# A change to a kernel

A Trainium2 kernel in Tile for eight cores. Each change is traced through the code before it is run; then its result is given, and at the end why.

## The inputs

From the reference program:

~~~python
kernel_name = 'mk_flamingo_gated_d1_seqx_r4_268c7f'
~~~

The reference program's inputs, by name, type and shape, before any split over the cores:

~~~text
x: bfloat16 [32, 128, 512]
ctx_2048: bfloat16 [32, 128, 512]
g_xattn: bfloat16 [1]
g_ffn: bfloat16 [1]
L0_xattn_q_w: bfloat16 [512, 512]
L0_xattn_q_b: bfloat16 [512]
L0_xattn_k_w: bfloat16 [512, 512]
L0_xattn_k_b: bfloat16 [512]
L0_xattn_v_w: bfloat16 [512, 512]
L0_xattn_v_b: bfloat16 [512]
L0_xattn_k_img_w: bfloat16 [512, 512]
L0_xattn_k_img_b: bfloat16 [512]
L0_xattn_v_img_w: bfloat16 [512, 512]
L0_xattn_v_img_b: bfloat16 [512]
L0_xattn_o_w: bfloat16 [512, 512]
L0_xattn_o_b: bfloat16 [512]
L0_xattn_norm_q_w: bfloat16 [512]
L0_xattn_norm_k_w: bfloat16 [512]
L0_xattn_norm_k_img_w: bfloat16 [512]
L0_ffn_gate_w: bfloat16 [512, 8]
L0_ffn_up_w: bfloat16 [512, 2048]
L0_ffn_down_w: bfloat16 [2048, 512]
L0_ffn_expert_weight: bfloat16 [512, 512]
L0_ffn_ln_gamma: bfloat16 [512]
L0_ffn_ln_beta: bfloat16 [512]
~~~

## The kernel

This version passes the check below. Lines that stand in the diff are not repeated here, as marked.

~~~python
import concourse.bass as bass
import concourse.tile as tile
from concourse import mybir
from concourse.libnrt import (
    PhysicalAddress,
    get_dma_mask_from_physical,
    logical_to_physical_core_id,
)
from concourse.masks import make_identity
BF = mybir.dt.bfloat16
F32 = mybir.dt.float32
# ... lines 12 to 17 stand in the diff
KC = 4
INTER = 2048
NI = INTER // P
def input_shard_spec():
    c8 = ("core_a", "core_b", "hbm")
    return {"x": (c8, None, None), "ctx_2048": (c8, None, None)}
def kernel(tc: tile.TileContext, ins: dict, outs: list) -> None:
    nc = tc.nc
    out = outs[0]
# ... lines 27 to 37 stand in the diff
        ctx_s = wk.tile([P, NB, D], BF, name="ctx_s", tag="raw", bufs=4)
        x_s = cst.tile([P, NB, D], BF, name="x_s")
        wk_s = wk.tile([P, KC, D], BF, name="wk_s", tag="raw", bufs=4)
        wq_s = wk.tile([P, KC, D], BF, name="wq_s", tag="raw", bufs=4)
        wv_s = wk.tile([P, KC, D], BF, name="wv_s", tag="raw", bufs=4)
        wo_s = wk.tile([P, KC, D], BF, name="wo_s", tag="raw", bufs=4)
        we_s = cst.tile([P, KC, D], BF, name="we_s")
        up_s = cst.tile([P, KC, INTER], BF, name="up_s")
        dn_s = cst.tile([P, NI, D], BF, name="dn_s")
        gw_s = cst.tile([P, KC, 8], BF, name="gw_s")
        vec = cst.tile([20, P], BF, name="vec")
        bo_row = cst.tile([1, D], BF, name="bo_row")
        gam_b = cst.tile([P, D], BF, name="gam_b")
        bet_b = cst.tile([P, D], BF, name="bet_b")
# ... lines 52 to 77 stand in the diff
        sp.dma_start(out=gw_s[:], in_=wview(ins["L0_ffn_gate_w"]))
        sp.dma_start(out=we_s[:], in_=wview(ins["L0_ffn_expert_weight"]))
        dnv = wview(ins["L0_ffn_down_w"])
        for h in range(2):
            sp.dma_start(out=dn_s[:, 8 * h : 8 * h + 8], in_=dnv[:, 8 * h : 8 * h + 8])
        onesms = cst.tile([P, P], BF, name="onesms")
        dve.memset(onesms[:], 1.0 / D)
        ones32 = cst.tile([P, 32], BF, name="ones32")
        dve.memset(ones32[:], 1.0)
        ones_row = cst.tile([1, P], BF, name="ones_row")
        dve.memset(ones_row[:], 1.0)
        eps5 = cst.tile([P, 1], F32, name="eps5")
        dve.memset(eps5[:], 1e-5)
        eps6 = cst.tile([P, 1], F32, name="eps6")
# ... lines 92 to 146 stand in the diff
        def rsqrt(o, i, eps, tag):
# ... lines 148 to 330 stand in the diff
                )
# ... lines 332 to 343 stand in the diff
                    tgt = PhysicalAddress.from_phys(phys[0])
                    if rank == 0:
                        if b == 0:
                            cc.wait_entry_barrier(synchronizes=[])
                        inc = sum(bin(get_dma_mask_from_physical(phys[r], phys[0])).count("1") for r in range(1, 8))
                        cc.wait_inc(cc.sems[b], inc, acquire=[recv[:, b]])
                        sp.dma_start(out=outv[:, b, 0, :], in_=fin[:, b, :])
                        sp.dma_start(out=outv[:, b, 1:8, :], in_=recv[:, b])
                    else:
                        mask = get_dma_mask_from_physical(phys[rank], phys[0])
                        cc.remote_dma(
                            recv[:, b, rank - 1, :], fin[:, b, :], remote_sem=cc.sems[b],
                            dma_engine_mask=mask, pid=tgt.pnc, routing_id=tgt.rid,
                        )
~~~

## The check

Each version is built for the chip and then run in the instruction-level simulator with its race detector on. The run must end, and the outputs must be finite and agree with the reference within bounds. A version can fail by a data race, a semaphore race, a deadlock, NaN or inf, wrong values, a read of memory that it has not written, or a refusal by the build. The simulator fills memory that was never written with NaN and refuses most reads of bytes that still belong to an earlier tile. Tile gives a tile its slot at its first write; tiles of one tag take their slots in the order in which the code first writes them, while other ready work may be reordered; a deadlock over slots is found when the kernel is built. The race detector takes semaphore waits and drains, with what follows from them, as order. Queue order serves between TensorE's matmuls and transposes, except in the row-tile case below; on another engine it does not order a compute instruction's write after an earlier compute instruction's read, whatever the distance. It also counts as data races, when nothing orders them, two engines on one PSUM bank and 32-partition quadrant, reads included; two matmuls from different row tiles of one tiling mode into one bank and quadrant; and two Pool instructions in which different Q7 cores both read or both write the same 16 partitions, the cores being counted from each operand's start partition. A wait on an engine's compute instruction covers its earlier compute instructions. Most reads of SBUF or PSUM bytes last written under another tensor's name are refused, padding included.

## Change 1, to the kernel above

~~~diff
--- before.py
+++ after.py
@@ -12,6 +12,7 @@
 ACT = mybir.ActivationFunctionType
 ALU = mybir.AluOpType
 AX = mybir.AxisListType
+ENG = mybir.EngineType
 P = 128
 D = 512
 NB = 4
@@ -27,11 +28,13 @@
     pe, act, dve, pool, sp = nc.tensor, nc.scalar, nc.vector, nc.gpsimd, nc.sync
     with tc.tile_pool(name="const", bufs=1) as cst, tc.tile_pool(
         name="work", bufs=2
-    ) as wk, tc.tile_pool(name="psum", bufs=2, space=bass.MemoryType.PSUM) as pp:
-        def ps(name, tag="m"):
+    ) as wk, tc.tile_pool(name="psum", bufs=1, space=bass.MemoryType.PSUM) as pp:
+        def ps(name, tag):
             return pp.tile([P, 512], F32, tag=tag, name=name)
-        def psb(name, tag="t"):
+        def psb(name, tag):
             return pp.tile([P, 1024], BF, tag=tag, name=name)
+        def ps2(name, tag):
+            return pp.tile([P, 2, 512], F32, tag=tag, name=name)
         act.preload_act_table_set("natural_log_exp_and_others")
         ident = cst.tile([P, P], BF, name="ident")
         make_identity(nc, ident[:])
@@ -52,26 +55,33 @@
         g_b = cst.tile([P, 2], BF, name="g_b")
         def wview(w):
             return w[:, :].rearrange("(k p) c -> p k c", p=P)
-        xv = ins["x"][:, :, :].rearrange("b p c -> p b c")
-        cxv = ins["ctx_2048"][:, :, :].rearrange("b p c -> p b c")
-        sp.dma_start(out=ctx_s[:, 0:2], in_=cxv[:, 0:2])
-        act.dma_start(out=wk_s[:, 0:2], in_=wview(ins["L0_xattn_k_img_w"])[:, 0:2])
-        sp.dma_start(out=ctx_s[:, 2:4], in_=cxv[:, 2:4])
-        act.dma_start(out=wk_s[:, 2:4], in_=wview(ins["L0_xattn_k_img_w"])[:, 2:4])
-        for i, n in enumerate(["q_b", "k_img_b", "norm_q_w", "norm_k_img_w", "v_img_b"]):
-            (sp, act)[i % 2].dma_start(
+        def ldvec(q, i, n):
+            q.dma_start(
                 out=vec[4 * i : 4 * i + 4, :],
                 in_=ins["L0_xattn_" + n][:].rearrange("(k p) -> k p", p=P),
             )
-        sp.dma_start(out=x_s[:], in_=xv)
-        act.dma_start(out=wq_s[:], in_=wview(ins["L0_xattn_q_w"]))
-        pool.dma_start(out=g_b[:, 0:1], in_=ins["g_xattn"][:].partition_broadcast(P))
-        pool.dma_start(out=g_b[:, 1:2], in_=ins["g_ffn"][:].partition_broadcast(P))
+        xv = ins["x"][:, :, :].rearrange("b p c -> p b c")
+        cxv = ins["ctx_2048"][:, :, :].rearrange("b p c -> p b c")
+        wkv = wview(ins["L0_xattn_k_img_w"])
+        sp.dma_start(out=ctx_s[:, 0:2], in_=cxv[:, 0:2])
+        act.dma_start(out=wk_s[:, 0:2], in_=wkv[:, 0:2])
+        sp.dma_start(out=ctx_s[:, 2:4], in_=cxv[:, 2:4])
+        act.dma_start(out=wk_s[:, 2:4], in_=wkv[:, 2:4])
+        ldvec(sp, 0, "q_b")
+        ldvec(act, 1, "k_img_b")
+        ldvec(sp, 2, "norm_q_w")
+        ldvec(act, 3, "norm_k_img_w")
+        ldvec(sp, 4, "v_img_b")
+        sp.dma_start(out=x_s[:, 0:2], in_=xv[:, 0:2])
+        sp.dma_start(out=x_s[:, 2:4], in_=xv[:, 2:4])
+        sp.dma_start(out=wq_s[:], in_=wview(ins["L0_xattn_q_w"]))
+        sp.dma_start(out=g_b[:, 0:1], in_=ins["g_xattn"][:].partition_broadcast(P))
+        sp.dma_start(out=g_b[:, 1:2], in_=ins["g_ffn"][:].partition_broadcast(P))
         sp.dma_start(out=wv_s[:], in_=wview(ins["L0_xattn_v_img_w"]))
         sp.dma_start(out=bo_row[:], in_=ins["L0_xattn_o_b"][:].unsqueeze(0))
         sp.dma_start(out=wo_s[:], in_=wview(ins["L0_xattn_o_w"]))
-        pool.dma_start(out=gam_b[:], in_=ins["L0_ffn_ln_gamma"][:].partition_broadcast(P))
-        pool.dma_start(out=bet_b[:], in_=ins["L0_ffn_ln_beta"][:].partition_broadcast(P))
+        sp.dma_start(out=gam_b[:], in_=ins["L0_ffn_ln_gamma"][:].partition_broadcast(P))
+        sp.dma_start(out=bet_b[:], in_=ins["L0_ffn_ln_beta"][:].partition_broadcast(P))
         upv = ins["L0_ffn_up_w"][:, :].rearrange("(k p) i -> p k i", p=P)
         for h in range(2):
             sp.dma_start(out=up_s[:, 2 * h : 2 * h + 2], in_=upv[:, 2 * h : 2 * h + 2])
@@ -92,55 +102,38 @@
         dve.memset(eps6[:], 1e-6)
         selc = cst.tile([P, 4], F32, name="selc")
         dve.tensor_reduce(
-            out=selc[:],
-            in_=ident[:].rearrange("p (j t) -> p t j", t=32)[:, 0:4, :],
-            axis=AX.X,
-            op=ALU.add,
+            out=selc[:], in_=ident[:].rearrange("p (j t) -> p t j", t=32)[:, 0:4, :], axis=AX.X, op=ALU.add
         )
         sel = cst.tile([P, 4, P], BF, name="sel")
         for g in range(4):
             dve.tensor_copy(out=sel[:, g, :], in_=selc[:, g : g + 1].to_broadcast([P, P]))
         mneg = [cst.tile([P, 4, 32], BF, name=f"mneg{b}") for b in range(NB)]
         for b in range(NB):
-            pool.memset(mneg[b][:], 0.0)
+            dve.memset(mneg[b][:], 0.0)
         tg = cst.tile([P, 2], F32, name="tg")
         tge = cst.tile([P, 2], F32, name="tge")
-        act.activation(out=tge[:], in_=g_b[:], func=ACT.Exp, scale=2.0)
-        dve.tensor_scalar(out=tge[:], in0=tge[:], scalar1=1.0, scalar2=None, op0=ALU.add)
-        dve.reciprocal(out=tge[:], in_=tge[:])
-        dve.tensor_scalar(out=tg[:], in0=tge[:], scalar1=-2.0, scalar2=1.0, op0=ALU.mult, op1=ALU.add)
         cv = cst.tile([P, 20], F32, name="cv")
-        pvec = psb("pvec")
-        pe.transpose(out=pvec[:, 0:20], in_=vec[:], identity=ident[0:20, 0:20])
-        dve.tensor_copy(out=cv[:], in_=pvec[:, 0:20])
         bq, bk, nq, nk, bv = (cv[:, 4 * i : 4 * i + 4] for i in range(5))
         wprod = cst.tile([P, 4], F32, name="wprod")
-        dve.scalar_tensor_tensor(out=wprod[:], in0=nq, scalar=float(32 ** -0.5), in1=nk, op0=ALU.mult, op1=ALU.mult)
         wbk = cst.tile([P, 4], F32, name="wbk")
-        dve.tensor_tensor(out=wbk[:], in0=wprod[:], in1=bk, op=ALU.mult)
         bvrep = cst.tile([P, KC, P], BF, name="bvrep")
-        for k in range(KC):
-            dve.tensor_copy(out=bvrep[:, k, :], in_=bv[:, k : k + 1].to_broadcast([P, P]))
-        cp_flip = [0]
-        def evac(o, i):
-            cp_flip[0] ^= 1
-            if cp_flip[0]:
-                dve.tensor_copy(out=o, in_=i)
+        def evac(eng, o, i):
+            if eng is act:
+                act.copy(out=o, in_=i)
             else:
-                act.copy(out=o, in_=i)
-        def transpose_all(dst, src):
-            for k2 in range(2):
-                t = psb("tp")
-                for kk in range(2):
-                    for r in range(4):
-                        k = 2 * k2 + kk
-                        pe.transpose(
-                            out=t[:, kk * 512 + r * P : kk * 512 + (r + 1) * P],
-                            in_=src[:, r, k * P : (k + 1) * P],
-                            identity=ident[:],
-                        )
-                evac(dst[:, 2 * k2 : 2 * k2 + 2, :], t[:].rearrange("p (a b) -> p a b", a=2))
-        def layernorm_stats(src, mv, rstd):
+                eng.tensor_copy(out=o, in_=i)
+        def TR(dst, src, k2, tag, eng):
+            t = psb("tp", tag)
+            for kk in range(2):
+                for r in range(4):
+                    k = 2 * k2 + kk
+                    pe.transpose(
+                        out=t[:, kk * 512 + r * P : kk * 512 + (r + 1) * P],
+                        in_=src[:, r, k * P : (k + 1) * P],
+                        identity=ident[:],
+                    )
+            evac(eng, dst[:, 2 * k2 : 2 * k2 + 2, :], t[:].rearrange("p (a b) -> p a b", a=2))
+        def stats(src, mv):
             st = wk.tile([P, 6], F32, name="bnst", tag="bnst", bufs=4)
             dve.bn_stats(out=st[:], in_=src)
             dve.bn_aggr(out=mv, in_=st[:])
@@ -148,183 +141,274 @@
             t = wk.tile(list(i.shape), F32, name="lnt", tag=tag, bufs=1)
             act.activation(out=t[:], in_=i, func=ACT.Ln, bias=eps)
             act.activation(out=o, in_=t[:], func=ACT.Exp, scale=-0.5)
-        ctxT = wk.tile([P, KC, D], BF, name="ctxT", tag="T", bufs=4)
-        transpose_all(ctxT, ctx_s)
-        wkT = wk.tile([P, KC, D], BF, name="wkT", tag="T", bufs=4)
-        transpose_all(wkT, wk_s)
-        def qk_proj(wT, rhsT, bias, ev_scale, ev_bias, dstT, nm):
-            pre = wk.tile([P, 4, D], BF, name=nm + "pre", tag="qkpre", bufs=1)
-            pms = ps(nm + "ms", "st")
-            for ob in range(4):
-                pq = ps(nm + "p")
+        def wkt(name):
+            return wk.tile([P, KC, D], BF, name=name, tag="T", bufs=4)
+        ctxT, wkT, xnT, wqT = wkt("ctxT"), wkt("wkT"), wkt("xnT"), wkt("wqT")
+        kT = cst.tile([P, 4, D], BF, name="kT")
+        qT = cst.tile([P, 4, D], BF, name="qT")
+        class Proj:
+            def __init__(self, nm, wT, rhsT, bias, ev_scale, ev_bias, dstT, mstag):
+                self.nm, self.wT, self.rhsT, self.bias = nm, wT, rhsT, bias
+                self.ev_scale, self.ev_bias, self.dstT, self.mstag = ev_scale, ev_bias, dstT, mstag
+                self.pre = wk.tile([P, 4, D], BF, name=nm + "pre", tag="qkpre", bufs=1)
+                self.sq = {}
+                self.bank = {}
+            def mm(self, ob):
+                if ob % 2 == 0:
+                    self.bank[ob // 2] = ps2(self.nm + "p", ("s", "st")[ob // 2])
+                pq = self.bank[ob // 2][:, ob % 2, :]
                 for k in range(KC):
                     pe.matmul(
-                        pq[:], wT[:, k, ob * P : (ob + 1) * P], rhsT[:, k, :],
+                        pq, self.wT[:, k, ob * P : (ob + 1) * P], self.rhsT[:, k, :],
                         start=(k == 0), stop=(k == KC - 1),
                     )
-                sq = wk.tile([P, D], BF, name=nm + "sq", tag="qksq", bufs=3)
-                act.activation(out=sq[:], in_=pq[:], func=ACT.Square, bias=bias[:, ob : ob + 1])
-                if ev_scale is None:
-                    dve.tensor_scalar(
-                        out=pre[:, ob, :], in0=pq[:], scalar1=ev_bias[:, ob : ob + 1], scalar2=None, op0=ALU.add
+                sq = self.sq[ob] = wk.tile([P, D], BF, name=self.nm + "sq", tag="qksq", bufs=3)
+                act.activation(out=sq[:], in_=pq, func=ACT.Square, bias=self.bias[:, ob : ob + 1])
+                if self.ev_scale is None:
+                    act.activation(
+                        out=self.pre[:, ob, :], in_=pq, func=ACT.Identity, bias=self.ev_bias[:, ob : ob + 1]
                     )
                 else:
-                    dve.tensor_scalar(
-                        out=pre[:, ob, :], in0=pq[:], scalar1=ev_scale[:, ob : ob + 1],
-                        scalar2=ev_bias[:, ob : ob + 1], op0=ALU.mult, op1=ALU.add,
+                    act.activation(
+                        out=self.pre[:, ob, :], in_=pq, func=ACT.Identity, bias=self.ev_bias[:, ob : ob + 1],
+                        scale=self.ev_scale[:, ob : ob + 1],
                     )
-                pe.matmul(pms[:], onesms[:], sq[:], start=(ob == 0), stop=(ob == 3))
-            r = wk.tile([P, D], BF, name=nm + "r", tag="qkr")
-            rsqrt(r[:], pms[:], eps6[:], "lnqk")
+            def ms(self, ob):
+                if ob == 0:
+                    self.pms = ps(self.nm + "ms", self.mstag)
+                pe.matmul(self.pms[:], onesms[:], self.sq[ob][:], start=(ob == 0), stop=(ob == 3))
+            def fin(self):
+                self.r = wk.tile([P, D], BF, name=self.nm + "r", tag="qkr")
+                rsqrt(self.r[:], self.pms[:], eps6[:], "lnqk")
+            def mul(self, ob):
+                dve.tensor_tensor(out=self.dstT[:, ob, :], in0=self.pre[:, ob, :], in1=self.r[:], op=ALU.mult)
+        with tc.manual_schedule(engines={ENG.PE, ENG.DVE, ENG.Activation}):
+            TR(ctxT, ctx_s, 0, "t", dve)
+            TR(ctxT, ctx_s, 1, "po", act)
+            TR(wkT, wk_s, 0, "ps", dve)
+            TR(wkT, wk_s, 1, "m", act)
+            pvec = psb("pvec", "t")
+            pe.transpose(out=pvec[:, 0:20], in_=vec[:], identity=ident[0:20, 0:20])
+            dve.tensor_copy(out=cv[:], in_=pvec[:, 0:20])
+            dve.scalar_tensor_tensor(
+                out=wprod[:], in0=nq, scalar=float(32 ** -0.5), in1=nk, op0=ALU.mult, op1=ALU.mult
+            )
+            dve.tensor_tensor(out=wbk[:], in0=wprod[:], in1=bk, op=ALU.mult)
+            mv1 = cst.tile([P, NB, 2], F32, name="mv1")
+            rs1 = cst.tile([P, NB], F32, name="rs1")
+            xn = cst.tile([P, NB, D], BF, name="xn")
+            K = Proj("k", wkT, ctxT, bk, wprod, wbk, kT, "po")
+            Q = Proj("q", wqT, xnT, bq, None, bq, qT, "po")
+            K.mm(0)
+            for b in range(NB):
+                stats(x_s[:, b, :], mv1[:, b, :])
+            nm1 = cst.tile([P, NB], F32, name="nm1")
+            dve.tensor_scalar(out=nm1[:], in0=mv1[:, :, 0], scalar1=-1.0, scalar2=None, op0=ALU.mult)
+            K.mm(1)
+            rsqrt(rs1[:], mv1[:, :, 1], eps5[:], "lns")
+            for b in range(NB):
+                pool.tensor_scalar(
+                    out=xn[:, b, :], in0=x_s[:, b, :], scalar1=nm1[:, b : b + 1], scalar2=rs1[:, b : b + 1],
+                    op0=ALU.add, op1=ALU.mult,
+                )
+            K.ms(0)
+            K.mm(2)
+            K.ms(1)
+            TR(wqT, wq_s, 0, "ps", dve)
+            K.mm(3)
+            K.ms(2)
+            TR(wqT, wq_s, 1, "m", dve)
+            TR(xnT, xn, 0, "t", dve)
+            K.ms(3)
+            TR(xnT, xn, 1, "ps", dve)
+            Q.mm(0)
+            K.fin()
             for ob in range(4):
-                dve.tensor_tensor(out=dstT[:, ob, :], in0=pre[:, ob, :], in1=r[:], op=ALU.mult)
-        kT = cst.tile([P, 4, D], BF, name="kT")
-        qk_proj(wkT, ctxT, bk, wprod, wbk, kT, "k")
-        mv1 = cst.tile([P, NB, 2], F32, name="mv1")
-        rs1 = cst.tile([P, NB], F32, name="rs1")
-        xn = cst.tile([P, NB, D], BF, name="xn")
-        for b in range(NB):
-            layernorm_stats(x_s[:, b, :], mv1[:, b, :], None)
-        rsqrt(rs1[:], mv1[:, :, 1], eps5[:], "lns")
-        for b in range(NB):
-            dve.tensor_scalar(
-                out=xn[:, b, :], in0=x_s[:, b, :], scalar1=mv1[:, b, 0:1], scalar2=rs1[:, b : b + 1],
-                op0=ALU.subtract, op1=ALU.mult,
-            )
-        xnT = wk.tile([P, KC, D], BF, name="xnT", tag="T", bufs=4)
-        transpose_all(xnT, xn)
-        wqT = wk.tile([P, KC, D], BF, name="wqT", tag="T", bufs=4)
-        transpose_all(wqT, wq_s)
-        qT = cst.tile([P, 4, D], BF, name="qT")
-        qk_proj(wqT, xnT, bq, None, bq, qT, "q")
-        wvT = wk.tile([P, KC, D], BF, name="wvT", tag="T", bufs=4)
-        transpose_all(wvT, wv_s)
-        V = cst.tile([P, NB, D], BF, name="V")
-        for b in range(NB):
-            pv = ps("pv", "m")
+                K.mul(ob)
+            Q.mm(1)
+            Q.ms(0)
+            Q.mm(2)
+            Q.ms(1)
+            wvT = wkt("wvT")
+            TR(wvT, wv_s, 0, "t", dve)
+            Q.mm(3)
+            Q.ms(2)
+            TR(wvT, wv_s, 1, "m", dve)
+            Q.ms(3)
+            V = cst.tile([P, NB, D], BF, name="V")
+            def VP(b, tag, eng):
+                pv = ps("pv", tag)
+                for k in range(KC):
+                    pe.matmul(
+                        pv[:], ctxT[:, k, b * P : (b + 1) * P], wvT[:, k, :], start=(k == 0), stop=(k == KC - 1)
+                    )
+                evac(eng, V[:, b, :], pv[:])
+            Q.fin()
+            for ob in range(4):
+                Q.mul(ob)
+            VP(0, "ps", act)
+            VP(1, "t", act)
+            act.activation(out=tge[:], in_=g_b[:], func=ACT.Exp, scale=2.0)
+            dve.tensor_scalar(out=tge[:], in0=tge[:], scalar1=1.0, scalar2=None, op0=ALU.add)
+            dve.reciprocal(out=tge[:], in_=tge[:])
+            dve.tensor_scalar(out=tg[:], in0=tge[:], scalar1=-2.0, scalar2=1.0, op0=ALU.mult, op1=ALU.add)
             for k in range(KC):
-                pe.matmul(pv[:], ctxT[:, k, b * P : (b + 1) * P], wvT[:, k, :], start=(k == 0), stop=(k == KC - 1))
-            evac(V[:, b, :], pv[:])
-        woT = wk.tile([P, KC, D], BF, name="woT", tag="T", bufs=4)
-        transpose_all(woT, wo_s)
-        pbias = ps("pbias")
-        for k in range(KC):
-            pe.matmul(pbias[:], bvrep[:, k, :], woT[:, k, :], start=(k == 0), stop=False)
-        pe.matmul(pbias[:], ones_row[:], bo_row[:], start=False, stop=True)
-        brep = cst.tile([P, D], F32, name="brep")
-        act.activation(out=brep[:], in_=pbias[:], func=ACT.Copy, scale=tg[:, 0:1])
-        gam2 = cst.tile([P, D], BF, name="gam2")
-        bet2 = cst.tile([P, D], BF, name="bet2")
-        pool.tensor_scalar(out=gam2[:], in0=gam_b[:], scalar1=tg[:, 1:2], scalar2=1.0, op0=ALU.mult, op1=ALU.mult)
-        pool.tensor_scalar(out=bet2[:], in0=bet_b[:], scalar1=tg[:, 1:2], scalar2=1.0, op0=ALU.mult, op1=ALU.mult)
-        x1b = cst.tile([P, NB, D], F32, name="x1b")
-        xn2T = cst.tile([P, KC, D], BF, name="xn2T")
-        for b in range(NB):
-            bs = slice(b * P, (b + 1) * P)
-            for j in range(4):
-                s = ps("s", "s")
-                rows = slice(32 * j, 32 * j + 32)
+                pool.tensor_copy(out=bvrep[:, k, :], in_=bv[:, k : k + 1].to_broadcast([P, P]))
+            woT = wkt("woT")
+            brep = cst.tile([P, D], F32, name="brep")
+            gam2 = cst.tile([P, D], BF, name="gam2")
+            bet2 = cst.tile([P, D], BF, name="bet2")
+            x1b = cst.tile([P, NB, D], F32, name="x1b")
+            xn2T = cst.tile([P, KC, D], BF, name="xn2T")
+            st_ = {}
+            def S(u):
+                b, jp = divmod(u, 2)
+                bs = slice(b * P, (b + 1) * P)
+                s = st_["s", u] = ps2("s", "s")
                 for g in range(4):
-                    pe.matmul(
-                        s[:, g * P : (g + 1) * P], qT[rows, g, bs], kT[rows, g, bs],
-                        start=True, stop=True, tile_position=(32 * j, 0),
-                    )
+                    for jj in range(2):
+                        j = 2 * jp + jj
+                        rows = slice(32 * j, 32 * j + 32)
+                        pe.matmul(
+                            s[:, jj, g * P : (g + 1) * P], qT[rows, g, bs], kT[rows, g, bs],
+                            start=True, stop=True, tile_position=(32 * j, 0),
+                        )
+            def MX(u):
+                b, jp = divmod(u, 2)
                 dve.tensor_reduce(
-                    out=mneg[b][:, j, 0:4], in_=s[:].rearrange("p (g k) -> p g k", g=4),
+                    out=mneg[b][:, 2 * jp : 2 * jp + 2, 0:4],
+                    in_=st_["s", u][:].rearrange("p a (g k) -> p a g k", g=4),
                     axis=AX.X, op=ALU.max, negate=True,
                 )
-            pm = psb("pm")
-            pe.transpose(out=pm[:, 0:P], in_=mneg[b][:].rearrange("p j t -> p (j t)"), identity=ident[:])
-            mT = wk.tile([P, P], BF, name="mT", tag="mT")
-            act.copy(out=mT[:], in_=pm[:, 0:P])
-            PT = wk.tile([P, 4, D], BF, name="PT", tag="PT")
-            for j in range(4):
-                st = ps("st", "st")
-                rows = slice(32 * j, 32 * j + 32)
+            def M(u):
+                b, jp = divmod(u, 2)
+                rows = slice(64 * jp, 64 * jp + 64)
+                pm = psb("pm", "t")
+                pe.transpose(
+                    out=pm[:, 0:P], in_=mneg[b][:].rearrange("p j t -> p (j t)"), identity=ident[:]
+                )
+                mT = st_["mT", u] = wk.tile([P, P], BF, name="mT", tag="mT")
+                act.copy(out=mT[rows, :], in_=pm[rows, 0:P])
+            def ST(u):
+                b, jp = divmod(u, 2)
+                bs = slice(b * P, (b + 1) * P)
+                if jp == 0:
+                    st_["PT", b] = wk.tile([P, 4, D], BF, name="PT", tag="PT")
+                st = ps2("st", "st")
+                mT = st_["mT", u]
                 for g in range(4):
-                    o = st[:, g * P : (g + 1) * P]
-                    pe.matmul(o, kT[rows, g, bs], qT[rows, g, bs], start=True, stop=False, tile_position=(32 * j, 0))
-                    pe.matmul(o, sel[rows, g, :], mT[rows, :], start=False, stop=True, tile_position=(32 * j, 0))
-                act.activation(out=PT[:, j, :], in_=st[:], func=ACT.Exp)
-            psm = ps("psm", "t")
-            po = ps("po")
-            for j in range(4):
-                rows = slice(32 * j, 32 * j + 32)
-                pe.matmul(psm[rows, :], ones32[:], PT[:, j, :], start=True, stop=True, tile_position=(0, 32 * j))
-            for g in range(4):
-                for j in range(4):
+                    for jj in range(2):
+                        j = 2 * jp + jj
+                        rows = slice(32 * j, 32 * j + 32)
+                        pe.matmul(
+                            st[:, jj, g * P : (g + 1) * P], kT[rows, g, bs], qT[rows, g, bs],
+                            start=True, stop=False, tile_position=(32 * j, 0),
+                        )
+                    for jj in range(2):
+                        j = 2 * jp + jj
+                        rows = slice(32 * j, 32 * j + 32)
+                        pe.matmul(
+                            st[:, jj, g * P : (g + 1) * P], sel[rows, g, :], mT[rows, :],
+                            start=False, stop=True, tile_position=(32 * j, 0),
+                        )
+                act.activation(out=st_["PT", b][:, 2 * jp : 2 * jp + 2, :], in_=st[:], func=ACT.Exp)
+            def PV(u):
+                b, jp = divmod(u, 2)
+                if jp == 0:
+                    st_["psm", b] = ps("psm", "ps")
+                    st_["po", b] = ps("po", "po")
+                psm, po, PT = st_["psm", b], st_["po", b], st_["PT", b]
+                for jj in range(2):
+                    j = 2 * jp + jj
                     rows = slice(32 * j, 32 * j + 32)
-                    h = 4 * g + j
-                    pe.matmul(
-                        po[rows, g * P : (g + 1) * P], V[:, b, h * 32 : h * 32 + 32], PT[:, j, g * P : (g + 1) * P],
-                        start=True, stop=True, tile_position=(0, 32 * j),
-                    )
-            rsum = wk.tile([P, D], F32, name="rsum", tag="rsum")
-            act.activation(out=rsum[:], in_=psm[:], func=ACT.Ln)
-            act.activation(out=rsum[:], in_=rsum[:], func=ACT.Exp, scale=-1.0)
-            aT = wk.tile([P, D], BF, name="aT", tag="aT")
-            dve.tensor_tensor(out=aT[:], in0=po[:], in1=rsum[:], op=ALU.mult)
-            pout = ps("pout")
-            for g in range(4):
-                pe.matmul(pout[:], aT[:, g * P : (g + 1) * P], woT[:, g, :], start=(g == 0), stop=(g == 3))
-            xb = wk.tile([P, D], F32, name="xb", tag="xb")
-            pool.tensor_tensor(out=xb[:], in0=x_s[:, b, :], in1=brep[:], op=ALU.add)
-            x1 = wk.tile([P, D], F32, name="x1", tag="x1")
-            dve.scalar_tensor_tensor(
-                out=x1[:], in0=pout[:], scalar=tg[:, 0:1], in1=xb[:], op0=ALU.mult, op1=ALU.add
-            )
-            pool.tensor_tensor(out=x1b[:, b, :], in0=x1[:], in1=bet2[:], op=ALU.add)
-            mv = wk.tile([P, 2], F32, name="mv2", tag="mv2")
-            rs = wk.tile([P, 1], F32, name="rs2", tag="rs2")
-            layernorm_stats(x1[:], mv[:], None)
-            rsqrt(rs[:], mv[:, 1:2], eps5[:], "lnx")
-            xn2 = wk.tile([P, D], BF, name="xn2", tag="xn2")
-            dve.tensor_scalar(
-                out=xn2[:], in0=x1[:], scalar1=mv[:, 0:1], scalar2=rs[:], op0=ALU.subtract, op1=ALU.mult
-            )
-            t = psb("tp2")
-            for k in range(KC):
-                pe.transpose(out=t[:, k * P : (k + 1) * P], in_=xn2[:, k * P : (k + 1) * P], identity=ident[:])
-            evac(xn2T[:, :, bs], t[:, 0:512].rearrange("p (k q) -> p k q", k=KC))
-        fin = cst.tile([P, NB, D], BF, name="fin")
-        recv = cst.tile([P, NB, 7, D], BF, name="recv")
-        hT = cst.tile([P, NI, D], BF, name="hT")
-        sc = cst.tile([P, NB], F32, name="sc")
-        for half in range(2):
-            hs = slice(half * 256, half * 256 + 256)
-            for i2 in range(NI // 2):
-                ph = ps("ph", ("m", "s", "st")[i2 % 3] if half else "m")
-                for ii in range(2):
-                    i = 2 * i2 + ii
+                    pe.matmul(psm[rows, :], ones32[:], PT[:, j, :], start=True, stop=True, tile_position=(0, 32 * j))
+                for g in range(4):
+                    for jj in range(2):
+                        j = 2 * jp + jj
+                        h = 4 * g + j
+                        rows = slice(32 * j, 32 * j + 32)
+                        pe.matmul(
+                            po[rows, g * P : (g + 1) * P], V[:, b, h * 32 : h * 32 + 32],
+                            PT[:, j, g * P : (g + 1) * P], start=True, stop=True, tile_position=(0, 32 * j),
+                        )
+            def N1(b):
+                rsum = st_["rsum", b] = wk.tile([P, D], F32, name="rsum", tag="rsum")
+                act.activation(out=rsum[:], in_=st_["psm", b][:], func=ACT.Ln)
+                act.activation(out=rsum[:], in_=rsum[:], func=ACT.Exp, scale=-1.0)
+                xb = st_["xb", b] = wk.tile([P, D], F32, name="xb", tag="xb")
+                pool.tensor_tensor(out=xb[:], in0=x_s[:, b, :], in1=brep[:], op=ALU.add)
+            def N2(b):
+                aT = st_["aT", b] = wk.tile([P, D], BF, name="aT", tag="aT")
+                dve.tensor_tensor(out=aT[:], in0=st_["po", b][:], in1=st_["rsum", b][:], op=ALU.mult)
+            def O(b):
+                pout = st_["pout", b] = ps("pout", "m")
+                aT = st_["aT", b]
+                for g in range(4):
+                    pe.matmul(pout[:], aT[:, g * P : (g + 1) * P], woT[:, g, :], start=(g == 0), stop=(g == 3))
+            def X1(b):
+                x1 = st_["x1", b] = wk.tile([P, D], F32, name="x1", tag="x1")
+                dve.scalar_tensor_tensor(
+                    out=x1[:], in0=st_["pout", b][:], scalar=tg[:, 0:1], in1=st_["xb", b][:],
+                    op0=ALU.mult, op1=ALU.add,
+                )
+                mv = wk.tile([P, 2], F32, name="mv2", tag="mv2")
+                nm = wk.tile([P, 1], F32, name="nm2", tag="nm2")
+                rs = wk.tile([P, 1], F32, name="rs2", tag="rs2")
+                stats(x1[:], mv[:])
+                dve.tensor_scalar(out=nm[:], in0=mv[:, 0:1], scalar1=-1.0, scalar2=None, op0=ALU.mult)
+                rsqrt(rs[:], mv[:, 1:2], eps5[:], "lnx")
+                xn2 = st_["xn2", b] = wk.tile([P, D], BF, name="xn2", tag="xn2")
+                pool.tensor_scalar(
+                    out=xn2[:], in0=x1[:], scalar1=nm[:], scalar2=rs[:], op0=ALU.add, op1=ALU.mult
+                )
+                pool.tensor_tensor(out=x1b[:, b, :], in0=x1[:], in1=bet2[:], op=ALU.add)
+            def X2(b, eng, tag="t"):
+                xn2 = st_["xn2", b]
+                t = psb("tp2", tag)
+                for k in range(KC):
+                    pe.transpose(out=t[:, k * P : (k + 1) * P], in_=xn2[:, k * P : (k + 1) * P], identity=ident[:])
+                evac(eng, xn2T[:, :, b * P : (b + 1) * P], t[:, 0:512].rearrange("p (k q) -> p k q", k=KC))
+            fin = cst.tile([P, NB, D], BF, name="fin")
+            recv = cst.tile([P, NB, 7, D], BF, name="recv")
+            hT = cst.tile([P, NI, D], BF, name="hT")
+            sc = cst.tile([P, NB], F32, name="sc")
+            def UP(half, i0, n, tag):
+                hs = slice(half * 256, half * 256 + 256)
+                ph = pp.tile([P, n, 256], F32, tag=tag, name="ph")
+                for ii in range(n):
+                    i = i0 + ii
                     for k in range(KC):
                         pe.matmul(
-                            ph[:, ii * 256 : ii * 256 + 256], up_s[:, k, i * P : (i + 1) * P], xn2T[:, k, hs],
+                            ph[:, ii, :], up_s[:, k, i * P : (i + 1) * P], xn2T[:, k, hs],
                             start=(k == 0), stop=(k == KC - 1),
                         )
-                rl = wk.tile([P, 2, 256], BF, name="rl", tag="rl", bufs=3)
-                act.activation(out=rl[:], in_=ph[:].rearrange("p (a b) -> p a b", a=2), func=ACT.Relu)
-                dve.tensor_tensor(out=hT[:, 2 * i2 : 2 * i2 + 2, hs], in0=rl[:], in1=rl[:], op=ALU.mult)
-            for b in (2 * half, 2 * half + 1):
+                rl = wk.tile([P, n, 256], BF, name="rl", tag="rl", bufs=2)
+                act.activation(out=rl[:], in_=ph[:], func=ACT.Relu)
+                dve.tensor_tensor(out=hT[:, i0 : i0 + n, hs], in0=rl[:], in1=rl[:], op=ALU.mult)
+            def GE(b, tg1, tg2):
                 bs = slice(b * P, (b + 1) * P)
-                pg = ps("pg")
+                pg = ps("pg", tg1)
                 for k in range(KC):
                     pe.matmul(pg[:, 0:8], xn2T[:, k, bs], gw_s[:, k, :], start=(k == 0), stop=(k == KC - 1))
                 m8 = wk.tile([P, 8], F32, name="m8", tag="m8")
                 dve.max(out=m8[:], in_=pg[:, 0:8])
                 dve.tensor_tensor(out=sc[:, b : b + 1], in0=m8[:, 0:1], in1=m8[:, 1:2], op=ALU.add)
-                py = ps("py")
+                py = ps("py", tg2)
                 for k in range(KC):
                     pe.matmul(py[:], xn2T[:, k, bs], we_s[:, k, :], start=(k == 0), stop=(k == KC - 1))
-                ysb = wk.tile([P, D], F32, name="ysb", tag="ysb")
+                ysb = st_["ysb", b] = wk.tile([P, D], F32, name="ysb", tag="ysb")
                 act.activation(out=ysb[:], in_=py[:], func=ACT.Copy, scale=sc[:, b : b + 1])
-                pd = ps("pd")
+            def DN(b, tag):
+                bs = slice(b * P, (b + 1) * P)
+                pd = st_["pd", b] = ps("pd", tag)
                 for i in range(NI):
                     pe.matmul(pd[:], hT[:, i, bs], dn_s[:, i, :], start=(i == 0), stop=(i == NI - 1))
+            def FIN(b):
                 y = wk.tile([P, D], F32, name="y", tag="y")
-                dve.tensor_tensor(out=y[:], in0=pd[:], in1=ysb[:], op=ALU.add)
+                dve.tensor_tensor(out=y[:], in0=st_["pd", b][:], in1=st_["ysb", b][:], op=ALU.add)
                 mv = wk.tile([P, 2], F32, name="mv3", tag="mv3")
                 rs = wk.tile([P, 1], F32, name="rs3", tag="rs3")
-                layernorm_stats(y[:], mv[:], None)
+                stats(y[:], mv[:])
                 rsqrt(rs[:], mv[:, 1:2], eps5[:], "lny")
                 dve.scalar_tensor_tensor(
                     out=y[:], in0=y[:], scalar=mv[:, 0:1], in1=gam2[:], op0=ALU.subtract, op1=ALU.mult
@@ -332,12 +416,106 @@
                 dve.scalar_tensor_tensor(
                     out=fin[:, b, :], in0=y[:], scalar=rs[:], in1=x1b[:, b, :], op0=ALU.mult, op1=ALU.add
                 )
+            S(0)
+            MX(0)
+            TR(woT, wo_s, 0, "m", act)
+            M(0)
+            S(1)
+            MX(1)
+            TR(woT, wo_s, 1, "po", act)
+            ST(0)
+            pbias = ps("pbias", "m")
+            for k in range(KC):
+                pe.matmul(pbias[:], bvrep[:, k, :], woT[:, k, :], start=(k == 0), stop=False)
+            pe.matmul(pbias[:], ones_row[:], bo_row[:], start=False, stop=True)
+            act.activation(out=brep[:], in_=pbias[:], func=ACT.Copy, scale=tg[:, 0:1])
+            pool.tensor_scalar(
+                out=gam2[:], in0=gam_b[:], scalar1=tg[:, 1:2], scalar2=1.0, op0=ALU.mult, op1=ALU.mult
+            )
+            pool.tensor_scalar(
+                out=bet2[:], in0=bet_b[:], scalar1=tg[:, 1:2], scalar2=1.0, op0=ALU.mult, op1=ALU.mult
+            )
+            M(1)
+            S(2)
+            MX(2)
+            VP(2, "m", dve)
+            ST(1)
+            PV(0)
+            M(2)
+            S(3)
+            MX(3)
+            VP(3, "m", dve)
+            PV(1)
+            ST(2)
+            N1(0)
+            M(3)
+            S(4)
+            N2(0)
+            MX(4)
+            ST(3)
+            PV(2)
+            O(0)
+            X1(0)
+            M(4)
+            S(5)
+            MX(5)
+            PV(3)
+            ST(4)
+            N1(1)
+            X2(0, dve)
+            M(5)
+            S(6)
+            N2(1)
+            MX(6)
+            ST(5)
+            PV(4)
+            O(1)
+            X1(1)
+            M(6)
+            S(7)
+            MX(7)
+            PV(5)
+            ST(6)
+            N1(2)
+            X2(1, dve)
+            M(7)
+            N2(2)
+            UP(0, 0, 4, "s")
+            ST(7)
+            PV(6)
+            O(2)
+            X1(2)
+            UP(0, 4, 2, "t")
+            PV(7)
+            N1(3)
+            UP(0, 6, 4, "st")
+            N2(3)
+            X2(2, dve)
+            O(3)
+            X1(3)
+            UP(0, 10, 4, "s")
+            UP(0, 14, 2, "m")
+            X2(3, dve)
+            GE(0, "t", "po")
+            DN(0, "ps")
+            GE(1, "t", "m")
+            FIN(0)
+            DN(1, "po")
+            UP(1, 0, 4, "s")
+            FIN(1)
+            UP(1, 4, 4, "st")
+            UP(1, 8, 4, "s")
+            UP(1, 12, 4, "st")
+            GE(2, "t", "m")
+            GE(3, "t", "ps")
+            DN(2, "po")
+            FIN(2)
+            DN(3, "s")
+            FIN(3)
         outv = out[:, :, :].rearrange("(r b) p c -> p b r c", r=8)
-        with tc.collective(
-            replica_groups=[list(range(8))], shared_outs=[recv[:]], sems=NB
-        ) as cc:
+        with tc.collective(replica_groups=[list(range(8))], shared_outs=[recv[:]], sems=NB) as cc:
             for b in range(NB):
-                for arm in tc.SwitchCoreId([mybir.EngineType.Pool, mybir.EngineType.SP], n=128):
+                for arm in tc.SwitchCoreId([ENG.Pool, ENG.SP], n=128):
                     base = arm.logical - arm.logical % 8
                     rank = arm.logical % 8
                     phys = [logical_to_physical_core_id(base + r) for r in range(8)]
~~~

### Trace

Step 1. The hunks in order.
- Imports: `ENG` names `mybir.EngineType`.
- Pools: the PSUM pool goes from `bufs=2` to `bufs=1`; `ps` and `psb` lose their default tags; `ps2` adds a `[P, 2, 512]` F32 tile.
- Loads: `ldvec` is added; x is loaded in two halves; the `act` load of wq and the `pool` loads of gates, gamma and beta move to `sp`.
- Set-up: the `mneg` memsets move to DVE; the gate, `cv`, `wprod` and `bvrep` computations move later; `evac` takes an engine; `TR` transposes one half; `stats` replaces `layernorm_stats`.
- Projections: a class `Proj` with `mm`, `ms`, `fin` and `mul`, tags "qkpre" (`bufs=1`), "qksq" (3) and "qkr"; the calls stand inside `tc.manual_schedule(engines={ENG.PE, ENG.DVE, ENG.Activation})`.
- Attention and FFN: cut into `S`, `MX`, `M`, `ST`, `PV`, `N1`, `N2`, `O`, `X1`, `X2`, `UP`, `GE`, `DN` and `FIN`, then issued in an interleaved list.
- Tail: collective formatting only, with `ENG` names.

Step 2. PSUM space. Tags "t", "po", "ps" and "m" take one bank each: `[P, 512]` F32 is 2048 bytes and `[P, 1024]` BF is 2048 bytes. Tags "s" and "st" take `[P, 2, 512]` F32, 4096 bytes, two banks each. `UP` with n=4 is 4·256·4 = 4096 bytes on "s" or "st"; with n=2 it is 2048 on "t" or "m". The sum is 4 + 4 = 8 banks, which is all of PSUM and no more. Each matmul output stays in one bank: `ph[:, ii, :]` is 1024 bytes at a multiple of 1024.

Step 3. Loads. Tag "raw" has four slots. `ctx_s`, `wk_s`, `wq_s` and `wv_s` take them, and `wo_s` is the fifth first write, so its DMA on `sp` waits for a slot, the earliest being that of `ctx_s`, whose readers are the first two `TR` calls. Those need `ctx_s`, queued at the head of `sp`, and `ident`. Behind `wo_s` stand gamma, beta and the FFN weights, none of which the first `TR` calls read. No cycle arises here.

Step 4. Early PE work and banks. `TR(ctxT, ctx_s, 0, "t", dve)`, then "po", "ps" and "m", then `pvec` on "t" after the DVE evacuation of the first. `wprod` and `wbk` on DVE precede `K.mm(0)`, whose ACT evacuation reads them. `K.mm(0)` and `K.mm(1)` share the "s" tile, `K.mm(2)` and `K.mm(3)` the "st" tile. PE writing the second bank while ACT reads the first is on different banks. These are ordered by true dependencies.

Step 5. Tag "qksq", three slots. K's squares 0, 1 and 2 fill them. `K.mm(3)` needs the slot of square 0, read by `K.ms(0)`, which stands before `K.mm(2)` on PE. `Q.mm(0)` writes a fifth square and needs the slot of square 1, read by `K.ms(1)`, also earlier. That rotation is live.

Step 6. Tag "qkpre", one slot. The constructor says `self.pre = wk.tile([P, 4, D], BF, name=nm + "pre", tag="qkpre", bufs=1)`. K and Q are both constructed before `K.mm(0)`, but slots are given at first write. K's first write is the Identity activation in `K.mm(0)`, so `kpre` holds the slot. Its writers are the ACT evacuations of `K.mm(0)` to `K.mm(3)`; its readers are the four `K.mul(ob)` calls, `in0=self.pre[:, ob, :]`, on DVE.

Does `qpre` get its first write only after those readers? The listed order is:
`TR(xnT, xn, 1, "ps", dve)`, `Q.mm(0)`, `K.fin()`, `for ob in range(4): K.mul(ob)`, `Q.mm(1)`.
`Q.mm(0)` contains `act.activation(out=self.pre[:, ob, :], in_=pq, func=ACT.Identity, ...)`, which is the first write of `qpre`. It stands before `K.fin()`.

Step 7. The wait chain by hand. On ACT the order from there is: Square of Q 0, Identity of Q 0 into `qpre`, Ln of `K.fin`, Exp of `K.fin` into `K.r`.
- The Identity of Q 0 needs the only "qkpre" slot, still owned by `kpre`.
- `kpre` is released after `K.mul(0)` to `K.mul(3)` on DVE.
- `K.mul(0)` reads `self.r`, written by the Exp in `rsqrt(self.r[:], self.pms[:], eps6[:], "lnqk")`.
- That Ln and Exp are ACT instructions issued after the Identity of Q 0.

Within the `manual_schedule` block Activation is among the named engines, so its code order is taken as its issue order. The Trainium skill describes ScalarE's queue as strict FIFO, so the Exp cannot pass a waiting Identity. The cycle is closed: Identity, slot, `K.mul`, `K.r`, Identity. Could another slot serve? `bufs=1` says no, and nothing else releases `kpre`. The body of `manual_schedule` is not printed; its name and its engine set are the ground for the fixed order.

Step 8. Could a looser order rescue it? If ACT were free to be reordered, `K.fin` would be ready after `K.ms(3)` and could go first. The block names Activation, so that escape rests on the construct not doing what it says.

Step 9. Remaining slots. "T" has four: `ctxT`, `wkT`, `wqT` and `xnT`. `wvT` can take the slot of `wkT`, free after `K.mm(3)`, and `woT` that of a Q operand after `Q.mm(3)`. "po" passes from `kms` to `qms`, whose first write is `Q.ms(0)` after `K.fin`; that is in a live order. "mT" has two: M(2) follows ST(0), the last reader of `mT` 0.

Step 10. Attention data. `M(u)` writes only `mT[rows, :]` for 64 rows, and `ST(u)` reads `mT` in 32-row slices within the same 64. `mneg[b]` is zeroed by the memset and `MX` fills the pair in hand before `M` transposes it, so no unwritten bytes reach PE. Row tiles 2·jp and 2·jp+1 write separate banks through `jj`, so two row tiles do not share a bank within a tile. `pool` operands (`x_s`, `nm1`, `rs1`, `xn2`, `bvrep` and others) are all SBUF, as GpSimd needs.

Step 11. Weighing. Space, banks, operand legality and attention data close. The single "qkpre" slot against `Q.mm(0)` placed before `K.fin()` does not close under the fixed Activation order. It is met on every such schedule, and as a cycle over a slot it would be found while the kernel is built, before any data hazard could show. The forecast is a deadlock.

Verdict before the run: it deadlocks (chance of passing: 6 in 100).

### Result

The version deadlocked.

~~~text
concourse.bass_interp.DeadlockException: Deadlock detected!
Tile qpre_237 (needed by I-341, InstActivation from kernel.py::168) is waiting for a slot of tag 'qkpre' of pool 'work' (bufs=1); all of that tag's slots are held by kpre_236.
If the tiles on a line above must be live at the same time, raise bufs= for their tag or give some of them another tag.
Core 0, ins I-344, InstActivation from kernel.py::142 deadlocked waiting for instruction I-341, InstActivation from kernel.py::168 to start in instruction I-344
Core 0, ins I-345, InstActivation from kernel.py::143 deadlocked waiting for instruction I-344, InstActivation from kernel.py::142 to complete in instruction I-345
Core 0, ins I-346, InstTensorTensor from kernel.py::184 deadlocked waiting for instruction I-345, InstActivation from kernel.py::143 to complete in instruction I-346
Core 0, ins I-347, InstTensorTensor from kernel.py::184 deadlocked waiting for instruction I-345, InstActivation from kernel.py::143 to complete in instruction I-347
Core 0, ins I-347, InstTensorTensor from kernel.py::184 deadlocked waiting for instruction I-346, InstTensorTensor from kernel.py::184 to start in instruction I-347
Core 0, ins I-348, InstTensorTensor from kernel.py::184 deadlocked waiting for instruction I-347, InstTensorTensor from kernel.py::184 to start in instruction I-348
Core 0, ins I-350, InstMatmult from kernel.py::161 deadlocked wait
~~~

## Trying a fix

Step 7 found it: I-341 is the Identity of `Q.mm(0)` wanting `qpre_237`, `kpre_236` holds "qkpre", I-344 and I-345 are `K.fin()`, I-346 onwards `K.mul`; the message is cut. Both must precede `Q.mm(0)`; a second slot would cost 4096 bytes.

~~~diff
--- before.py
+++ after.py
@@ -222,8 +222,8 @@
             K.ms(3)
             TR(xnT, xn, 1, "ps", dve)
-            Q.mm(0)
             K.fin()
             for ob in range(4):
                 K.mul(ob)
+            Q.mm(0)
             Q.mm(1)
             Q.ms(0)
~~~

`K.fin()` waits only for `K.ms(3)`, earlier on PE, so `K.mul` can finish and release `kpre` before the Identity of Q 0. PE and DVE keep their order, and no space total changes. The "qksq" slot for Q 0 is still freed by `K.ms(1)`. The remaining risk is a fault further down that the deadlock hid; the later "s", "st", "po", "ps", "mT" and "PT" rotations were followed and show no cycle. A pass is likely. Chance of passing: 88 in 100.

The patched version passed the check.

The pass confirms that Activation's order closed the cycle; the patched version was not run on a chip. It cures the fault with the single slot kept. It gives up placing Q 0's Square and Identity ahead of `K.fin()`. "Both must precede" says too much: `Q.mm(0)` has no DVE instruction, so moving `K.mul` leaves DVE's order as it was, and its need was not tested alone. "I-346 onwards" overreaches: I-350 is `InstMatmult`.

## Why change 1 failed

A tile gets its slot at first write and frees it after its last use. Inside `tc.manual_schedule` a named engine issues in code order, so where the new tile must take the old tile's slot, nothing queued there behind the new tile's first write may be a use of the old tile or what such a use needs. In the kernel before the change, `qk_proj` for "k" listed its multiplies before "q" wrote its `pre`, and no manual order applied, so `bufs=1` was safe.

On a chip. The build stops while the instructions are being ordered, so no program exists and nothing reaches a chip.

The trace in hindsight. Steps 6 and 7 decided it, and they hold. Step 7 rested on the unprinted body of `manual_schedule`. The message settles that doubt: I-344 waits for I-341 to start, although the two touch different tiles, so Activation was not free to reorder. Step 8's escape is closed by the same line. The patched version passed with one "qkpre" slot, which bears out that the listed order was at fault.

Recounted and right: eight PSUM banks in step 2, the fifth square taking the slot of square 1 in step 5, four "T" slots in step 9.

To carry over. When a kernel moves to a fixed engine order and two stages are interleaved, check for each tag whose slots are reused that no use of the old tile is queued, on that engine, behind the first write of the new tile, or depends on anything queued there.
